# A change to a kernel

A Trainium2 kernel in Tile. Each change is traced through the code before it is run; then its result is given, and at the end why.

## The inputs

From the reference program:

~~~python
kernel_name = 'mk_gnn_ffn_d4_gnn_r16_bab3b4'
~~~

The reference program's inputs, by name, type and shape:

~~~text
x: float32 [625, 512]
src: int32 [20000]
dst: int32 [20000]
edge_attr_4: float32 [20000, 4]
edge_attr_8: float32 [20000, 8]
L0_gnn_W1: float32 [512, 512]
L0_gnn_b1: float32 [512]
L0_gnn_W2: float32 [512, 512]
L0_gnn_b2: float32 [512]
L0_ffn_Ws: float32 [512, 8]
L0_ffn_bs: float32 [8]
L0_ffn_W1: float32 [8, 512, 128]
L0_ffn_b1: float32 [8, 128]
L0_ffn_W2: float32 [8, 128, 512]
L0_ffn_b2: float32 [8, 512]
L1_gnn_W_up0: float32 [128, 128]
L1_gnn_W_up1: float32 [128, 128]
L1_gnn_W_mlp1: float32 [8, 64]
L1_gnn_W_mlp2: float32 [64, 64]
L1_gnn_W_mlp3: float32 [64, 64]
L1_gnn_W_mlp4: float32 [64, 512]
L1_gnn_W_out0: float32 [256, 128]
L1_gnn_W_out1: float32 [256, 128]
L1_ffn_W1: float32 [128, 512]
L1_ffn_b1: float32 [128]
L1_ffn_W2: float32 [128, 128]
L1_ffn_b2: float32 [128]
L1_ffn_W3: float32 [512, 128]
L1_ffn_b3: float32 [512]
L2_gnn_W: float32 [512, 1024]
L2_gnn_b: float32 [512]
L2_ffn_W_ih: float32 [4, 2048, 512]
L2_ffn_W_hh: float32 [4, 2048, 512]
L2_ffn_b_ih: float32 [4, 2048]
L2_ffn_b_hh: float32 [4, 2048]
L2_ffn_W_sel: float32 [4, 1536]
L2_ffn_b_sel: float32 [4]
L3_gnn_W_l: float32 [512, 512]
L3_gnn_b_l: float32 [512]
L3_gnn_W_r: float32 [512, 512]
L3_gnn_gamma: float32 [512]
L3_gnn_beta: float32 [512]
L3_ffn_w_q: float32 [512, 512]
L3_ffn_keys: float32 [8, 256, 2, 32]
L3_ffn_weight_down_embed: float32 [4096, 512]
L3_ffn_weight_up_embed: float32 [4096, 512]
~~~

## The kernel

This version passes the check below. Parts that the changes do not touch are left out, as marked.

~~~python
import math
from contextlib import ExitStack
import concourse.bass as bass
import concourse.tile as tile
from concourse import mybir
from concourse.bass import ds
from concourse.masks import make_identity
from concourse._compat import with_exitstack
F32 = mybir.dt.float32
BF16 = mybir.dt.bfloat16
F16 = mybir.dt.float16
I32 = mybir.dt.int32
# ... lines 13 to 18 left out
PE = mybir.EngineType.PE
DVE = mybir.EngineType.DVE
N = 625
# ... lines 22 to 28 left out
NG = EJ // EG
# ... lines 30 to 34 left out
def kernel_body(ctx: ExitStack, tc: tile.TileContext, a: dict, out: bass.AP):
    nc = tc.nc
    keep = ctx.enter_context(tc.tile_pool(name="keep", bufs=1))
    dram = ctx.enter_context(tc.tile_pool(name="dram", bufs=1, space=DRAM))
# ... lines 39 to 42 left out
    ident = keep.tile([128, 128], F32, name="ident")
    make_identity(nc, ident)
    ones = keep.tile([128, 128], F32, name="ones")
# ... lines 46 to 51 left out
    hall = adjm[:, 0:4 * N].rearrange("p (t b) -> p t b", b=4)
# ... lines 53 to 88 left out
    with tc.tile_pool(name="w0", bufs=1) as w0:
# ... lines 90 to 109 left out
        with tc.tile_pool(name="ab1", bufs=1) as ab1, tc.tile_pool(name="ab", bufs=4) as ab:
# ... lines 111 to 118 left out
            for o, w in HALVES:
                with tc.tile_pool(name="abps", bufs=1, space=PSUM) as abps:
                    acc = [abps.tile([P, w], F32, name=f"adj{i}") for i in range(NT)]
                    for j in range(EJ):
                        hs = ab.tile([P, N], F16, name="hs")
# ... lines 124 to 132 left out
        with tc.tile_pool(name="l0", bufs=1) as l0, tc.tile_pool(name="l0w", bufs=2) as l0w, \
                tc.tile_pool(name="l0ps", bufs=2, space=PSUM) as psum:
# ... lines 135 to 211 left out
    up = dram.tile([N, 512], F32, name="up")
    with tc.tile_pool(name="l1", bufs=1) as l1:
# ... lines 214 to 239 left out
        with tc.tile_pool(name="l1u", bufs=1) as l1u, tc.tile_pool(name="l1uw", bufs=2) as l1uw, \
                tc.tile_pool(name="l1ups", bufs=2, space=PSUM) as psum:
# ... lines 242 to 308 left out
        with tc.tile_pool(name="ed", bufs=1) as ed, \
# ... lines 310 to 324 left out
            with tc.tile_critical(), ExitStack() as sems:
                te, ac, ve, gp = nc.tensor, nc.scalar, nc.vector, nc.gpsimd
                h3w = h3T.rearrange("p g e -> p (g e)")
                def semaphore(name):
                    return sems.enter_context(nc.semaphore(f"l1_{name}"))
                def take(engine, sem, n):
                    engine.wait_ge(sem, n).then_inc(sem, -n)
                p2d_t, p2d_s, p2a, p2e, e2p, a2p, a2p_h, d2a, d2p, d2d, d2g, g2g, g2d_arm = (semaphore(n) for n in (
# ... lines 333 to 341 left out
                ve.sem_inc(d2g, EG)
                for v in range(EG):
                    gp.inc_swdge_sem([g2d[v]], [16], mode="add")
                for i in range(NT):
                    name, only, cur, end = loop(gp, "g", i)
                    nc.br(name, engines=only)
                    with nc.body(name, valid_engines=only):
                        j = gp.snap(cur, min_val=0, max_val=EJ - EG)
                        for v in range(EG):
                            gp.tensor_copy(who[:, v:v + 1], src_i[:, ds(j + v, 1)]).wait_op(
                                d2g, v + 1, "sem-ge").then_inc(g2g, 1)
                            take(gp, g2g, 1)
                            gp.inc_swdge_sem([g2d[v]], [16], mode="sub")
                            gp.sem_inc(g2d_arm, 1)
# ... lines 356 to 363 left out
                for i in range(NT):
                    name, only, cur, end = loop(ve, "d", i)
                    nc.br(name, engines=only)
                    with nc.body(name, valid_engines=only):
                        j = ve.snap(cur, min_val=0, max_val=EJ - EG)
                        for v in range(EG):
# ... lines 370 to 372 left out
                            ve.tensor_scalar(hot[b], nodes[:, tok(i)], dst_f[:, ds(j + v, 1)], None,
                                             ALU.is_equal).wait_op(p2d_s, v + 1, "sem-ge")
# ... lines 375 to 378 left out
                            ve.scalar_tensor_tensor(d2, se[v][:, 2, :], y[2], d1, ALU.mult,
                                                    ALU.add).wait_op(
                                d2d, 3 * v + 1, "sem-ge").then_inc(d2d, 1)
                            ve.tensor_tensor(
                                aw[b], tp[b][:, 0:256].rearrange("p (k v) -> p k v", k=2),
                                se[v][:, 0:1, :].to_broadcast([P, 2, 128]), ALU.mult).wait_op(
                                p2d_t, v + 1, "sem-ge").then_inc(d2a, 1)
                            ve.scalar_tensor_tensor(d3, se[v][:, 3, :], y[3], d2, ALU.mult,
                                                    ALU.add).wait_op(
                                d2d, 3 * v + 2, "sem-ge").then_inc(d2d, 1)
# ... lines 389 to 392 left out
                            ve.tensor_tensor(msg[b][1][:, 0, :], tp[b][:, 384:512], d3,
                                             ALU.mult).wait_op(
                                d2d, 3 * v + 3, "sem-ge").then_inc(d2p, 1)
# ... lines 396 to 402 left out
                ac.sem_inc(e2p, 2)
                for i in range(NT):
# ... lines 405 to 407 left out
                    with nc.body(name, valid_engines=only):
                        j = ac.snap(cur, min_val=0, max_val=EJ - EG)
                        for v in range(EG):
                            b = v % 2
                            if v == 0:
                                ac.copy(h3g, h3w[:, ds(ac.snap(cg, min_val=0,
                                                               max_val=(NG - 1) * 2 * P),
                                                       2 * P)]).then_inc(a2p_h, 1)
                            ac.wait_ge(p2a, v + 1)
                            for m in range(4):
                                last = ac.activation(msg[b][0][:, m, :], aw[b][:, min(m, 1), :],
                                                     AF.Copy, scale=ea4[:, m, ds(j + v, 1)])
                                if m == 0:
                                    last.wait_op(d2a, v + 1, "sem-ge")
# ... lines 422 to 428 left out
                    flat = [ms[k][:, i].rearrange("p m v -> p (m v)") for k in range(2)]
# ... lines 430 to 433 left out
                    ac.copy(flat[1][:, 128:512], acc[i % 2][1][:, 128:512]).then_inc(e2p, 1)
                def radial(v):
# ... lines 436 to 438 left out
                    if v == 0:
                        mm.wait_op(a2p_h, 1, "sem-ge")
                    mm.then_inc(p2d_t, 1)
                def sums(i, v, n):
                    for k in range(2):
# ... lines 444 to 446 left out
                        mm.wait_op(d2p if k else a2p, n, "sem-ge").then_inc(p2d_s if k else p2a, 1)
                te.sem_inc(p2d_s, 2)
                te.sem_inc(p2a, 2)
# ... lines 450 to 481 left out
        with tc.tile_pool(name="l1ow", bufs=2) as l1ow, \
                tc.tile_pool(name="l1ops", bufs=2, space=PSUM) as psum:
# ... lines 484 to 501 left out
    with tc.tile_pool(name="w2", bufs=1) as w2:
# ... lines 503 to 505 left out
        with tc.tile_pool(name="rk", bufs=1) as rk, tc.tile_pool(name="rkw", bufs=3) as rkw:
# ... lines 507 to 526 left out
            hs = rk.tile([128, N], F32, name="hs")
            layernorm(rkw, y0, x[0:1, 0:1, :], 1)
            with tc.tile_pool(name="rkps0", bufs=1, space=PSUM) as psum:
# ... lines 530 to 551 left out
            df, big = (rk.tile([128, steps], F32, name=n) for n in ("df", "big"))
            cnt = rk.tile([128, 1], F32, name="moved")
            flag = rk.tile([1, 1], I32, name="flag")
            with tc.tile_pool(name="rkps", bufs=1, space=PSUM) as psum:
# ... lines 556 to 558 left out
                with tc.tile_critical(), ExitStack() as sems:
                    te, ac, ve = nc.tensor, nc.scalar, nc.vector
                    three = [PE, mybir.EngineType.Activation, DVE]
                    class Channel:
                        def __init__(self, name, reader):
                            self.sem = sems.enter_context(nc.semaphore(name))
                            self.reader, self.n = reader, 0
                        def mark(self, ins):
                            ins.then_inc(self.sem, 1)
                            self.n += 1
                            return self, self.n
                    def after(ins, token):
                        return ins.wait_op(token[0].sem, token[1], "sem-ge") if token else ins
                    def wait(engine, token):
                        return engine.wait_ge(token[0].sem, token[1])
# ... lines 574 to 576 left out
                    a2p, p2a, p2d, d2a, a2d, d2p, d2d = channels
# ... lines 578 to 582 left out
                    with nc.body("rk_sweep", valid_engines=three):
                        ready = [None] * 3
                        for old, new in ((vs[0], vs[1]), (vs[1], vs[0])):
# ... lines 586 to 592 left out
                            for s in range(4):
# ... lines 594 to 623 left out
                                elif s == 3:
# ... lines 625 to 632 left out
                                    for ch in chunks:
# ... lines 634 to 637 left out
                                        ready[ch] = d2a.mark(wait(ve, t))
# ... lines 639 to 649 left out
                        d2p.mark(wait(ve, dd))
                        ready = d2a.mark(wait(ve, dd))
# ... lines 652 to 657 left out
            with tc.tile_pool(name="rkps2", bufs=2, space=PSUM) as psum:
# ... lines 659 to 674 left out
        with tc.tile_pool(name="l2", bufs=1) as l2, tc.tile_pool(name="l2w", bufs=2) as l2w, \
                tc.tile_pool(name="l2ps", bufs=2, space=PSUM) as psum:
# ... lines 677 to 697 left out
        with tc.tile_pool(name="gxk", bufs=1) as gxk:
            nT = gxk.tile([128, NC, N], F32, name="nT")
            with tc.tile_pool(name="gxn", bufs=1) as gxn, \
                    tc.tile_pool(name="gxps0", bufs=2, space=PSUM) as psum:
# ... lines 702 to 704 left out
            with tc.tile_pool(name="gxw", bufs=2) as gxw, \
                    tc.tile_pool(name="gxps", bufs=3, space=PSUM) as psum:
# ... lines 707 to 722 left out
                for cb in range(16):
# ... lines 724 to 727 left out
                    go = gxw.tile([128, N, 4], F32, name="go")
                    for b in range(4):
                        col = bi[:, cb * 4 + b:cb * 4 + b + 1]
                        for o, w in HALVES:
                            ps = psum.tile([128, w], F32, name="mm")
                            product(ps, [(wih[:, c, b * 128:(b + 1) * 128], nT[:, c, o:o + w])
                                         for c in range(NC)])
                            if o == 0:
                                nc.vector.tensor_scalar(go[:, o:o + w, b], ps, col, None, ALU.add)
# ... lines 737 to 743 stand in the diff
            nc.vector.memset(xr, 0.0)
            nc.sync.dma_start(xr[0:M], bass.AP(tensor=xl.tensor, offset=xl.offset + 8,
                                          ap=[[8 * LC, M], [1, 8 * LC]]))
            wsel = ls.tile([128, 8, 8], F32, name="wsel")
            nc.sync.dma_start(wsel, a["L2_ffn_W_selhc"])
# ... lines 749 to 758 stand in the diff
            nc.vector.memset(ff, 0.0)
            h = ls.tile([128, 4, M], F32, name="h")
            hm = ls.tile([128, 4, 4, M], F32, name="hm")
            col = {n: ls.tile([128, w], F32, name=n) for n, w in
# ... lines 763 to 765 left out
            mbx = ls.tile([128, 4, M], F32, name="mbx")
            hot_m = ls.tile([128, M], F32, name="hot_m")
            gm = ls.tile([128, 4, 4, 4, M], F32, name="gm")
            g2 = ls.tile([128, 2, 8 * M], F32, name="g2")
            gs = ls.tile([128, 16 * M], F32, name="gs")
# ... lines 771 to 795 stand in the diff
            px = psum.tile([128, 512], F32, name="px")
            for t in (pig, pf, po, px):
                nc.vector.memset(t, 0.0)
            zero = ls.tile([1, 512], BF16, name="zero")
            nc.vector.memset(zero, 0.0)
            g0 = ls.tile([128, 4, 4], F32, name="g0")
            nc.sync.dma_start(g0, gx[:, 0:4, 0, :])
            c0, h0 = ls.tile([128, 4], F32, name="c0"), ls.tile([128, 4], F32, name="h0")
            s3 = [ls.tile([128, 4], F32, name=f"s3{i}") for i in range(3)]
            nc.scalar.activation(s3[0], g0[:, 0, :], AF.Sigmoid)
            nc.scalar.activation(s3[1], g0[:, 1, :], AF.Tanh)
            nc.vector.tensor_tensor(c0, s3[0], s3[1], ALU.mult)
# ... lines 808 to 813 stand in the diff
            with tc.tile_critical(), ExitStack() as sems:
                def semaphore(name):
                    return sems.enter_context(nc.semaphore(f"ls_{name}"))
                def take(engine, sem, n):
                    engine.wait_ge(sem, n).then_inc(sem, -n)
# ... lines 819 to 827 stand in the diff
                    if half == 0:
                        engine.br_eq(go_on, 0, on_true=end, on_false=second)
                    else:
                        engine.br_ne(go_on, 0, on_true=first, on_false=end)
                te = nc.tensor
                at, left, any_r, hot_r, go_on, test = (te.alloc_register(f"ls_{n}") for n in (
# ... lines 834 to 854 left out
                def logits(of_h):
                    if not of_h:
                        step = te.snap(at, min_val=0, max_val=8 * (LC - 1))
                        te.matmul(pl, ident[:, 0:M], xr[:, ds(step, 8)], start=True, stop=False)
                    for k in range(4):
                        mm = te.matmul(pl, h[:, k, :] if of_h else cs[:, k, :],
                                       wsel[:, k + (0 if of_h else 4), :], start=False,
                                       stop=(of_h and k == 3))
                        if k == 0:
                            mm.wait_op(d2p_h if of_h else a2p, 1, "sem-ge")
                    return mm
                def new_hot(engine, hot, most, test):
                    engine.reg_mov(hot, 0)
                    for c, bit in ((1, 7), (2, 11), (3, 15)):
                        engine.reg_alu(test, most, bit, ALU.logical_shift_right)
                        engine.reg_alu(test, test, 1, ALU.bitwise_and)
# ... lines 871 to 877 stand in the diff
                    logits(False)
                    te.br("ls_h")
                with nc.body("ls_h", valid_engines=only):
# ... lines 881 to 883 left out
                    with nc.body(f"ls_go{c}", valid_engines=only):
                        te.br_eq(hot_r, c, on_true=f"ls_hot{c}", on_false=nxt)
                order = (2, 0, 3, 1)
# ... lines 887 to 894 stand in the diff
                        te.br_eq(any_r, none, on_true=f"ls_one{c}", on_false="ls_more")
                    with nc.body(f"ls_one{c}", valid_engines=only):
                        te.br(f"ls_rest{c}")
                with nc.body("ls_more", valid_engines=only):
                    others(True)
                    te.wait_ge(d2p_o, 1)
                    te.reg_alu(test, any_r, 15 << 4 * order[0], ALU.bitwise_and)
                    te.br_ne(test, 0, on_true=f"ls_add{order[0]}", on_false=f"ls_if{order[1]}")
                for i, c in enumerate(order):
                    nxt = f"ls_if{order[i + 1]}" if i < 2 else f"ls_add{order[3]}"
                    if 0 < i < 3:
                        with nc.body(f"ls_if{c}", valid_engines=only):
                            te.reg_alu(test, any_r, 15 << 4 * c, ALU.bitwise_and)
# ... lines 908 to 925 left out
                for c in (1, 0, 2, 3):
                    with nc.body(f"ls_rest{c}", valid_engines=only):
                        for dst, o in ((pf, 256), (po, 384)):
                            mms = gates(c, hm[:, c], dst, o, 128, range(4), True, True)
                            if o == 256:
                                mms[0].wait_op(d2p_o, 1, "sem-ge")
                            mms[-1].then_inc(p2d, 1)
                        te.br("ls_next")
                with nc.body("ls_next", valid_engines=only):
                    for sem in (d2p_h, d2p_m, d2p_f, d2p_o, a2p):
                        take(te, sem, 1)
                    te.reg_add(at, at, 8)
                    te.reg_add(left, left, -1)
                    te.br_eq(left, 1, on_true="ls_count", on_false="ls_near")
                with nc.body("ls_count", valid_engines=only):
# ... lines 941 to 946 stand in the diff
                    te.br_eq(left, 0, on_true="ls_chunk", on_false="ls_step")
                with nc.body("ls_chunk", valid_engines=only):
                    te.reg_mov(left, CH)
# ... lines 950 to 954 left out
                with nc.body("ls_wrap", valid_engines=only):
                    te.br_lt(at, 8 * LC, on_true="ls_mid", on_false="ls_pass")
                with nc.body("ls_mid", valid_engines=only):
                    logits(False)
                    te.reg_load(go_on, flag.bitcast(I32)).wait_op(d2p_h, 1, "sem-ge")
                    te.br_eq(go_on, 0, on_true="ls_end0", on_false="ls_h")
                with nc.body("ls_pass", valid_engines=only):
                    te.reg_mov(at, 0)
                    te.reg_load(go_on, flag.bitcast(I32)).wait_op(d2p_e, 1, "sem-ge")
                    take(te, d2p_e, 1)
# ... lines 965 to 967 left out
                    te.br("ls_end")
                with nc.body("ls_end1", valid_engines=only):
# ... lines 970 to 977 stand in the diff
                class Count:
                    n = 0
                def mark(ins):
                    ins.then_inc(d2d, 1)
                    Count.n += 1
                    return Count.n
                def after(ins, n, sem=None):
                    return ins.wait_op(sem or d2d, n, "sem-ge")
# ... lines 986 to 988 left out
                    return t.rearrange("p (g b r) -> p g b r", g=g, r=32)[:, :, :, 0:M]
                def hot_input(o, g):
                    r = ve.snap(ring_v, min_val=0, max_val=GW * 28 + 4 * (CH - 1)) + o * GW
                    return ringv[:, ds(r, g * GW)].rearrange(
                        "p (g m r b) -> p g r b m", g=g, m=M, b=4)[:, :, 0]
                for sem in (d2p_h, d2d, a2d):
                    ve.sem_inc(sem, 1)
# ... lines 996 to 1013 stand in the diff
                                     ALU.mult).then_inc(d2p_o, 1)
# ... lines 1015 to 1020 stand in the diff
                def last_gates(f_input, o_input):
                    n = mark(after(ve.transpose(col["tf"], pf[:, 0:128]), 4, p2d))
                    after(ve.tensor_tensor(gv(col["gf"], 1), tv(col["tf"], 1), f_input(), ALU.add),
                          n).then_inc(d2a, 1)
                    mark(after(ve.tensor_tensor(cc[:, 2:8 * M + 1:2], col["si"], col["tg"],
                                                ALU.mult), 2, a2d))
                    n = mark(after(ve.transpose(col["to"], po[:, 0:128]), 5, p2d))
                    ve.wait_ge(d2d, n)
                    after(ve.tensor_tensor_scan(cc[:, 0:8 * M], ff, cc[:, 1:8 * M + 1], 0.0,
                                                ALU.mult, ALU.add), 3, a2d).then_inc(d2a, 1)
                    ve.tensor_tensor(gv(col["go"], 1), tv(col["to"], 1), o_input(),
                                     ALU.add).then_inc(d2a, 1)
                with nc.body("ls_va", valid_engines=only_v):
# ... lines 1034 to 1037 left out
                    ve.sem_inc(d2d, begun + 10 - Count.n)
                    ve.br("ls_vt")
                with nc.body("ls_vo", valid_engines=only_v):
                    Count.n = begun
                    mark(ve.tensor_copy(hot_m, mbx.rearrange("p c m -> p (c m)")[:, ds(ve.snap(
                        hot_v, min_val=0, max_val=3) * M, M)]))
# ... lines 1044 to 1049 left out
                    ve.wait_ge(d2d, n)
                    n = mark(after(ve.transpose(col["txi"], px[:, 0:256]), 1, p2d_x))
                    after(ve.tensor_tensor(gv(col["gig"]), tv(col["txi"]), gv(col["ui"]), ALU.add),
                          n).then_inc(d2a, 1)
                    n = mark(ve.transpose(col["txf"], px[:, 256:512]))
                    ve.wait_ge(g2d, 2)
                    u = mark(after(ve.tensor_tensor(
                        gv(col["uf"]), tv(col["txf"]), gv(gs[:, 8 * M:16 * M]), ALU.add), n))
                    ve.wait_ge(d2d, u)
                    last_gates(lambda: gv(col["uf"][:, 0:4 * M], 1),
                               lambda: gv(col["uf"][:, 4 * M:8 * M], 1))
                    take(ve, p2d_x, 1)
# ... lines 1062 to 1071 stand in the diff
                    take(ve, p2d, 5)
# ... lines 1073 to 1079 stand in the diff
                    take(ve, s2d_e, 1)
# ... lines 1081 to 1089 stand in the diff
                    for sem in (d2g_e, d2s_e):
                        ve.sem_inc(sem, 1)
                    ve.reg_load(on_v, flag.bitcast(I32))
                    ve.reg_mov(left_v, CH)
                    most_of(ve, any_v, any_v)
# ... lines 1095 to 1103 stand in the diff
                    ve.reg_alu(ring_v, half_v, 16 * GW, ALU.mult)
                    ve.reg_alu(any_v, hot_v, 4 * GW, ALU.mult)
                    ve.reg_add(ring_v, ring_v, any_v)
                    take(ve, filled_v, 1)
                    ve.br_eq(t_v, LC, on_true="ls_pass_v", on_false="ls_go_v")
                with nc.body("ls_pass_v", valid_engines=only_v):
# ... lines 1110 to 1116 stand in the diff
                        n = mark(ve.tensor_copy(state_of[:, :, 0:1], first.unsqueeze(2)))
# ... lines 1118 to 1141 stand in the diff
                            d2a, 4 * u + 1, "sem-ge")
                        ac.activation(col["tg"], col["gig"][:, 4 * M:8 * M], AF.Tanh).then_inc(
                            a2d, 1)
                        ac.activation(ff[:, 1:8 * M:2], col["gf"], AF.Sigmoid).wait_op(
                            d2a, 4 * u + 2, "sem-ge").then_inc(a2d, 1)
                        ac.activation(col["tc"], cc[:, 1:8 * M + 1:2], AF.Tanh).wait_op(
                            d2a, 4 * u + 3, "sem-ge").then_inc(a2p, 1)
                        ac.activation(col["so"], col["go"], AF.Sigmoid).wait_op(
# ... lines 1150 to 1172 stand in the diff
                    with nc.body(f"ls_g{half}", valid_engines=only_g):
                        take(gp, filled, 1)
                        n = 0
                        for u in range(CH):
                            for g in range(2):
                                for q in range(2):
                                    ins = gp.tensor_tensor(
# ... lines 1180 to 1182 left out
                                        mbx.unsqueeze(2).to_broadcast([128, 4, 4, M]),
                                        ALU.mult)
                                    ins.wait_op(d2g, u + 1, "sem-ge").then_inc(g2g, 1)
                                gv = gm[:, :, 2 * g:2 * g + 2].rearrange(
                                    "p c g b m -> p c (g b m)")
                                gp.tensor_tensor(g2, gv[:, 0:2], gv[:, 2:4], ALU.add).wait_op(
                                    g2g, n + 2, "sem-ge").then_inc(g2g, 1)
                                gp.tensor_tensor(
# ... lines 1191 to 1214 stand in the diff
                        take(gp, d2g_e, 1)
                        gp.reg_load(on_g, flag.bitcast(I32)).then_inc(g2d_e, 1)
                        back(gp, on_g, half, "ls_g0", "ls_g1", "ls_gend")
                nc.switch_bb("ls_gend")
                sy = nc.sync
                on_s, next_s = sy.alloc_register("ls_on_s"), sy.alloc_register("ls_next_s")
                only_s = [mybir.EngineType.SP]
                gxv = gx[:, :, 1:N, :].rearrange("p c (m r) b -> p c m (r b)", m=M)
                def fill(half, r):
                    for c in range(16):
                        sy.dma_start(ring[:, half, c].rearrange("p m r b -> p m (r b)"),
                                     gxv[:, c, :, ds(r, 4 * CH)]).then_inc(landed, 16)
                    take(sy, landed, 16 * 16)
                    sy.sem_inc(filled, 1)
                    sy.sem_inc(filled_v, 1)
                sy.sem_inc(s2d_e, 1)
# ... lines 1231 to 1234 left out
                for half in (1, 0):
# ... lines 1236 to 1242 left out
                    with nc.body(f"ls_sw{half}", valid_engines=only_s):
                        take(sy, freed, 1)
                        take(sy, d2s_e, 1)
                        sy.reg_load(on_s, flag.bitcast(I32)).then_inc(s2d_e, 1)
                        back(sy, on_s, 1 - half, "ls_s1", "ls_s0", "ls_send")
                nc.switch_bb("ls_send")
    with tc.tile_pool(name="l3", bufs=1) as l3:
# ... lines 1250 to 1264 left out
        with tc.tile_pool(name="l3g", bufs=1) as l3g, tc.tile_pool(name="l3w", bufs=2) as l3w, \
                tc.tile_pool(name="l3ps", bufs=2, space=PSUM) as psum:
# ... lines 1267 to 1311 left out
        with tc.tile_pool(name="pr", bufs=1) as pr, tc.tile_pool(name="prw", bufs=2) as prw, \
                tc.tile_pool(name="prps", bufs=2, space=PSUM) as psum:
# ... lines 1314 to 1325 left out
            for t in range(NT):
# ... lines 1327 to 1332 left out
                for h in range(8):
# ... lines 1334 to 1352 left out
                    flat = sc.rearrange("p i j -> p (i j)")
# ... lines 1354 to 1369 left out
                pm = psum.tile([128, 2, P], F32, name="tr")
# ... lines 1371 to 1427 left out
~~~

## The check

Each version is built for the chip and then run in the instruction-level simulator with its race detector on. The run must end, and the outputs must be finite and agree with the reference within bounds. A version can fail by a data race, a semaphore race, a deadlock, NaN or inf, wrong values, a read of memory that it has not written, or a refusal by the build. The simulator fills memory that was never written with NaN and refuses most reads of bytes that still belong to an earlier tile. Tile gives a tile its slot at its first write; tiles of one tag take their slots in the order in which the code first writes them, while other ready work may be reordered; a deadlock over slots is found when the kernel is built.

## Change 1, to the kernel above

~~~diff
--- before.py
+++ after.py
@@ -737,7 +737,8 @@
                             else:
                                 nc.scalar.activation(go[:, o:o + w, b], ps, AF.Identity, bias=col)
                     nc.scalar.dma_start(gx[:, cb], go)
-        M, LC, CH = 8, (N - 1) // 8, 6
+        M, CH = 13, 4
+        LC = (N - 1) // M
         with tc.tile_pool(name="ls", bufs=1) as ls, \
                 tc.tile_pool(name="lsps", bufs=1, space=PSUM) as psum:
             xr = ls.tile([128, 8 * LC], F32, name="xr")
@@ -749,10 +750,11 @@
             ringv = ls.tile([128, 128 * M * CH + 4 * CH], F32, name="ring")
             ring = ringv[:, 0:128 * M * CH].rearrange("p (h c m r b) -> p h c m r b", h=2, c=16,
                                                       m=M, b=4)
-            NS = 2 * (LC // CH)
+            NS = LC // CH
             seen = ls.tile([128, NS * 8 * M], F32, name="seen")
-            nc.vector.memset(seen[:, 0:NS * 4 * M], 1e18)
-            nc.vector.memset(seen[:, NS * 4 * M:NS * 8 * M], -1e18)
+            nc.vector.memset(seen, 1e6)
+            now = ls.tile([128, 8 * M], F32, name="now")
+            nc.vector.memset(now, 2e6)
             cc = ls.tile([128, 8 * M + 1], F32, name="cc")
             cs = cc[:, 1:8 * M + 1].rearrange("p (k m two) -> p k m two", k=4, two=2)[:, :, :, 0]
             ff = ls.tile([128, 8 * M], F32, name="ff")
@@ -771,25 +773,42 @@
             mx = ls.tile([M, 8], F32, name="mx")
             ix = ls.tile([M, 8], U32, name="ix")
             ix_f = ls.tile([M, 1], F32, name="ix_f")
-            md = ls.tile([M, 4, M], F32, name="md")
+            mdv = ls.tile([M, 5 * M + 1], F32, name="md")
+            md = mdv[:, 0:4 * M].rearrange("p (c m) -> p c m", m=M)
+            nc.vector.memset(mdv, 0.0)
+            nc.vector.tensor_copy(mdv[:, 4 * M:5 * M], ident[0:M, 0:M])
+            nc.vector.tensor_copy(mdv[:, 5 * M:5 * M + 1], ident[0:M, 0:1])
             cells = ls.tile([1, 1], F32, name="cells")
-            wj = ls.tile([1, 4, M], F32, name="wj")
-            wtab = ls.tile([1, 4, 4, M], F32, name="wtab")
-            for c in range(4):
-                nc.vector.memset(wtab[:, :, c], 16.0 ** c + 2.0 ** 20)
-            for c in range(4):
-                nc.vector.memset(wtab[:, c, c], 2.0 ** 20)
-            wc = ls.tile([1, 4, M], F32, name="wc")
-            nc.vector.tensor_copy(wc, wtab[:, 0])
+            W1 = 5 * M + 1
+            wj = ls.tile([1, W1], F32, name="wj")
+            wtab = ls.tile([1, 4 * W1], F32, name="wtab")
+            nc.vector.memset(wtab, 0.0)
+            for g in range(4):
+                for c in range(4):
+                    if c != g:
+                        o = g * W1 + c * M
+                        nc.vector.memset(wtab[:, o:o + M], 16.0 ** c)
+                nc.vector.memset(wtab[:, (g + 1) * W1 - 1:(g + 1) * W1], 2.0 ** 23)
+            wc = ls.tile([1, W1], F32, name="wc")
+            nc.vector.tensor_copy(wc, wtab[:, 0:W1])
+            hs = ls.tile([128, 4, M], F32, name="hs")
+            nc.vector.memset(hs, 0.0)
             state = ls.tile([128, 2, 4, M], F32, name="state")
-            df, dq, ind = (ls.tile([128, 8 * M], F32, name=n) for n in ("df", "dq", "ind"))
+            df, dq, dr = (ls.tile([128, 8 * M], F32, name=n) for n in ("df", "dq", "dr"))
+            ind = ls.tile([128, M + 1], F32, name="ind")
+            nc.vector.memset(ind, 0.0)
+            awake = ls.tile([128, M], F32, name="awake")
+            nc.vector.memset(awake, 1.0)
             flag = ls.tile([1, 1], F32, name="flag")
             cell = ls.tile([M, 4, M], F32, name="cell")
             nc.gpsimd.iota(cell, pattern=[[1, 4], [0, M]], base=0, channel_multiplier=0,
                            allow_small_or_imprecise_dtypes=True)
             pl = psum.tile([M, 8], F32, name="pl")
-            mb = psum.tile([128, 4, M], F32, name="mb")
-            pcnt = psum.tile([1, 8 * M], F32, name="pcnt")
+            mbv = psum.tile([128, 5 * M + 1], F32, name="mb")
+            mb = mbv[:, 0:4 * M].rearrange("p (c m) -> p c m", m=M)
+            up = mbv[:, 4 * M:5 * M].bitcast(I32).unsqueeze(1).to_broadcast([128, 4, M])
+            pcnt = psum.tile([1, M + 1], F32, name="pcnt")
+            pm = psum.tile([M, 2], F32, name="pm")
             pig = psum.tile([128, 512], F32, name="pig")
             pf = psum.tile([128, 512], F32, name="pf")
             po = psum.tile([128, 512], F32, name="po")
@@ -808,6 +827,7 @@
             nc.scalar.activation(s3[1], c0, AF.Tanh)
             nc.scalar.activation(s3[2], g0[:, 3, :], AF.Sigmoid)
             nc.vector.tensor_tensor(h0, s3[1], s3[2], ALU.mult)
+            nc.gpsimd.memset(hall, 0.0)
             nc.vector.tensor_copy(hall[:, 0, :], h0)
             nc.vector.tensor_copy(cs, c0.unsqueeze(2).to_broadcast([128, 4, M]))
             nc.vector.tensor_copy(h, h0.unsqueeze(2).to_broadcast([128, 4, M]))
@@ -819,9 +839,9 @@
                 p2d, d2a, a2d, d2d, a2p, d2g, g2d, g2g, p2d_x = (semaphore(n) for n in (
                     "p2d", "d2a", "a2d", "d2d", "a2p", "d2g", "g2d", "g2g", "p2d_x"))
                 d2p_h, d2p_m, d2p_f, d2p_o = (semaphore(f"d2p_{n}") for n in "hmfo")
-                d2p_e, d2a_e, d2g_e, d2s_e, s2d_e, g2d_e, a2d_e, a2g_e, a2a_e, g2p_e = (
+                d2p_e, d2a_e, d2g_e, d2s_e, s2d_e, g2d_e, a2d_e, a2g_e, a2a_e, g2p_e, g2a_e = (
                     semaphore(f"{n}_e") for n in ("d2p", "d2a", "d2g", "d2s", "s2d", "g2d", "a2d",
-                                                  "a2g", "a2a", "g2p"))
+                                                  "a2g", "a2a", "g2p", "g2a"))
                 freed, filled, filled_v, landed = (semaphore(n) for n in (
                     "freed", "filled", "filled_v", "landed"))
                 def back(engine, go_on, half, first, second, end):
@@ -871,7 +891,7 @@
                         engine.reg_alu(test, test, c, ALU.mult)
                         engine.reg_add(hot, hot, test)
                 def most_of(engine, most, cells_r):
-                    engine.reg_alu(most, cells_r, 0x3333, ALU.add)
+                    engine.reg_alu(most, cells_r, (7 - M // 2) * 0x1111, ALU.add)
                     engine.reg_alu(most, most, 0x8888, ALU.bitwise_and)
                 te.br_ne(left, 0, on_true="ls_step", on_false="ls_end")
                 with nc.body("ls_step", valid_engines=only):
@@ -887,8 +907,7 @@
                 for c in (1, 0, 2, 3):
                     with nc.body(f"ls_hot{c}", valid_engines=only):
                         gates(c, h, pig, 0, 256, (0, 1), True, False)
-                        te.matmul(mb.rearrange("p c m -> p (c m)"), ones[0:M, :],
-                                  md.rearrange("p c m -> p (c m)"), start=True, stop=True).wait_op(
+                        te.matmul(mbv, ones[0:M, :], mdv, start=True, stop=True).wait_op(
                             d2p_m, 1, "sem-ge").then_inc(p2d, 1)
                         gates(c, h, pig, 0, 256, (2, 3), True, True)[-1].then_inc(p2d, 1)
                         te.reg_load(any_r, cells.bitcast(I32)).wait_op(d2p_f, 1, "sem-ge")
@@ -941,6 +960,9 @@
                     te.wait_ge(g2p_e, 1)
                     te.matmul(pcnt, ones[:, 0:1], ind, start=True, stop=True).wait_op(
                         d2p_h, 1, "sem-ge")
+                    for i in range(2):
+                        te.matmul(pm[:, i:i + 1], ind[:, i:i + M], ones[:, 0:1], start=True,
+                                  stop=True)
                     take(te, g2p_e, 1)
                     te.br("ls_near")
                 with nc.body("ls_near", valid_engines=only):
@@ -970,8 +992,8 @@
                     te.br("ls_end")
                 nc.switch_bb("ls_end")
                 ve = nc.vector
-                hot_v, on_v, t_v, left_v, any_v, half_v, ring_v = (
-                    ve.alloc_register(f"ls_v{n}") for n in range(7))
+                hot_v, on_v, t_v, left_v, any_v, half_v, ring_v, own_v, tp_v = (
+                    ve.alloc_register(f"ls_v{n}") for n in range(9))
                 only_v = [DVE]
                 hallv = hall[:, 1:N, :].rearrange("p (m r) b -> p r b m", m=M)
                 GW = M * CH * 4
@@ -996,18 +1018,23 @@
                 for r in (hot_v, t_v, half_v, ring_v):
                     ve.reg_mov(r, 0)
                 ve.reg_mov(on_v, 1)
+                ve.reg_mov(own_v, 1)
+                ve.reg_mov(tp_v, LC - 1)
                 ve.reg_mov(left_v, CH)
                 take(ve, filled_v, 1)
                 ve.br_ne(on_v, 0, on_true="ls_v", on_false="ls_vend")
+                def step_h(r):
+                    return hallv[:, ds(ve.snap(r, min_val=0, max_val=LC - 1), 1)].rearrange(
+                        "p r b m -> p (r b) m")
                 with nc.body("ls_v", valid_engines=only_v):
                     Count.n = 1
                     n = mark(after(ve.max(mx, pl), 1, p2d))
                     n = mark(after(ve.max_index(ix, mx, pl), n))
                     n = mark(after(ve.tensor_copy(ix_f, ix[:, 0:1]), n))
                     after(ve.scalar_tensor_tensor(
-                        md, cell, ix_f, ident[0:M, 0:M].unsqueeze(1).to_broadcast([M, 4, M]),
+                        md, cell, ix_f, mdv[:, 4 * M:5 * M].unsqueeze(1).to_broadcast([M, 4, M]),
                         ALU.is_equal, ALU.mult), n).then_inc(d2p_m, 1)
-                    after(ve.scalar_tensor_tensor(wj, mb[0:1], 1.0, wc, ALU.mult, ALU.mult,
+                    after(ve.scalar_tensor_tensor(wj, mbv[0:1], 1.0, wc, ALU.mult, ALU.mult,
                                                   accum_out=cells), 2, p2d).then_inc(d2p_f, 1)
                     ve.tensor_tensor(hm, h.unsqueeze(1).to_broadcast([128, 4, 4, M]),
                                      mb.unsqueeze(2).to_broadcast([128, 4, 4, M]),
@@ -1015,6 +1042,8 @@
                     take(ve, g2d, 2)
                     n = mark(ve.tensor_copy(mbx, mb))
                     ve.wait_ge(d2d, n).then_inc(d2g, 1)
+                    n = mark(ve.tensor_copy(step_h(tp_v), hs))
+                    mark(after(ve.tensor_copy(hs, step_h(t_v)), n))
                     ve.reg_load(any_v, cells.bitcast(I32))
                     ve.br_eq(any_v, none, on_true="ls_va", on_false="ls_vo")
                     begun = Count.n
@@ -1062,10 +1091,9 @@
                     assert Count.n == begun + 10, Count.n - begun
                     ve.br("ls_vt")
                 flat = [col[q].rearrange("p (b m) -> p b m", m=M) for q in ("so", "tc")]
-                def new_h(t):
+                def new_h():
                     after(ve.tensor_tensor(h, *flat, ALU.mult), 1, a2d).then_inc(d2p_h, 1)
-                    return ve.tensor_tensor(
-                        hallv[:, ds(t, 1)].rearrange("p r b m -> p (r b) m"), *flat, ALU.mult)
+                    return after(ve.copy_predicated(hs, up, h), 1, d2p_h)
                 with nc.body("ls_vt", valid_engines=only_v):
                     Count.n = begun + 10
                     take(ve, a2d, 3)
@@ -1073,7 +1101,7 @@
                     take(ve, d2d, Count.n)
                     ve.reg_add(ring_v, ring_v, 4)
                     ve.reg_add(left_v, left_v, -1)
-                    t = ve.snap(t_v, min_val=0, max_val=LC - 1)
+                    ve.reg_mov(tp_v, t_v)
                     ve.reg_add(t_v, t_v, 1)
                     ve.br_eq(left_v, 0, on_true="ls_vl", on_false="ls_vh")
                 with nc.body("ls_vl", valid_engines=only_v):
@@ -1081,9 +1109,15 @@
                     take(ve, g2d_e, 1)
                     take(ve, a2d_e, 1)
                     ve.tensor_reduce(flag, pcnt, AX.X, ALU.add)
+                    ve.scalar_tensor_tensor(
+                        mdv[:, 4 * M:5 * M],
+                        pm[:, ds(ve.snap(own_v, min_val=0, max_val=1), 1)].to_broadcast([M, M]),
+                        0.0, mdv[:, 4 * M:5 * M], ALU.is_gt, ALU.mult)
+                    ve.tensor_copy(awake, mbv[:, 4 * M:5 * M])
+                    ve.reg_mov(own_v, 1)
                     ve.br("ls_vh")
                 with nc.body("ls_vh", valid_engines=only_v):
-                    new_h(t).then_inc(d2d, 1)
+                    new_h().then_inc(d2d, 1)
                     ve.br_eq(left_v, 0, on_true="ls_chunk_v", on_false="ls_v")
                 with nc.body("ls_chunk_v", valid_engines=only_v):
                     ve.wait_ge(d2d, 1).then_inc(d2a_e, 1)
@@ -1095,9 +1129,7 @@
                     ve.br_eq(any_v, 0, on_true="ls_turn", on_false="ls_new_v")
                 with nc.body("ls_new_v", valid_engines=only_v):
                     new_hot(ve, hot_v, any_v, ring_v)
-                    ve.tensor_copy(wc.rearrange("p c m -> p (c m)"),
-                                   wtab.rearrange("p g c m -> p (g c m)")[:, ds(ve.snap(
-                                       hot_v, min_val=0, max_val=3) * (4 * M), 4 * M)])
+                    ve.tensor_copy(wc, wtab[:, ds(ve.snap(hot_v, min_val=0, max_val=3) * W1, W1)])
                     ve.br("ls_turn")
                 with nc.body("ls_turn", valid_engines=only_v):
                     ve.reg_alu(half_v, half_v, 1, ALU.bitwise_xor)
@@ -1110,7 +1142,8 @@
                     ve.wait_ge(a2d_e, 1)
                     Count.n = 1
                     for i, state_of in enumerate((h, cs)):
-                        n = mark(ve.tensor_copy(state[:, i], state_of))
+                        n = mark(ve.copy_predicated(state[:, i], up, state_of))
+                    n = mark(ve.tensor_copy(mdv[:, 4 * M:5 * M], ident[0:M, 0:M]))
                     ve.wait_ge(d2d, n)
                     for i, (state_of, first) in enumerate(((h, h0), (cs, c0))):
                         mark(ve.tensor_copy(state_of[:, :, 1:M], state[:, i, :, 0:M - 1]))
@@ -1118,24 +1151,19 @@
                     ve.wait_ge(d2d, n).then_inc(d2p_e, 1)
                     ve.sem_inc(d2d, 1 - n)
                     ve.reg_mov(t_v, 0)
+                    ve.reg_mov(own_v, 0)
                     ve.br("ls_go_v")
                 with nc.body("ls_go_v", valid_engines=only_v):
                     ve.br_ne(on_v, 0, on_true="ls_v", on_false="ls_vend")
                 nc.switch_bb("ls_vend")
+                ve.tensor_copy(step_h(tp_v), hs)
                 ac = nc.scalar
-                on_a, s_a, less_a = (ac.alloc_register(f"ls_a{n}") for n in range(3))
+                on_a = ac.alloc_register("ls_on_a")
                 only_a = [mybir.EngineType.Activation]
                 ac.sem_inc(a2p, 1)
                 ac.sem_inc(a2d_e, 1)
                 ac.sem_inc(a2g_e, 1)
-                ac.reg_mov(s_a, 0)
                 nc.br("ls_a", engines=only_a)
-                def turn(engine, s_r, less):
-                    engine.reg_add(s_r, s_r, 8 * M)
-                    engine.reg_alu(less, s_r, NS * 8 * M, ALU.is_lt)
-                    engine.reg_alu(s_r, s_r, less, ALU.mult)
-                def place(engine, s_r):
-                    return ds(engine.snap(s_r, min_val=0, max_val=(NS - 1) * 8 * M), 8 * M)
                 with nc.body("ls_a", valid_engines=only_a):
                     for u in range(CH):
                         ac.activation(col["si"], col["gig"][:, 0:4 * M], AF.Sigmoid).wait_op(
@@ -1150,23 +1178,22 @@
                             d2a, 4 * u + 4, "sem-ge").then_inc(a2d, 1)
                     take(ac, d2a, 4 * CH)
                     take(ac, d2a_e, 1)
-                    now = seen[:, place(ac, s_a)].rearrange("p (s k m) -> p s k m", s=2, m=M)
-                    ac.activation(now[:, 0], h, AF.Identity)
-                    ac.activation(now[:, 1], cs, AF.Identity).then_inc(a2a_e, 1)
+                    take(ac, g2a_e, 1)
+                    nv = now.rearrange("p (s k m) -> p s k m", s=2, m=M)
+                    ac.activation(nv[:, 0], h, AF.Identity)
+                    ac.activation(nv[:, 1], cs, AF.Identity).then_inc(a2a_e, 1)
                     ac.wait_ge(a2a_e, 1).then_inc(a2g_e, 1)
                     ac.sem_inc(a2d_e, 1)
                     take(ac, a2a_e, 1)
-                    turn(ac, s_a, less_a)
                     ac.reg_load(on_a, flag.bitcast(I32))
                     ac.br_ne(on_a, 0, on_true="ls_a", on_false="ls_aend")
                 nc.switch_bb("ls_aend")
                 gp = nc.gpsimd
-                on_g, s_g, o_g, less_g = (gp.alloc_register(f"ls_g{n}") for n in range(4))
+                on_g, s_g, less_g = (gp.alloc_register(f"ls_g{n}") for n in range(3))
                 only_g = [mybir.EngineType.Pool]
                 gp.sem_inc(g2d, 2)
                 gp.sem_inc(g2d_e, 1)
                 gp.reg_mov(s_g, (NS - 1) * 8 * M)
-                gp.reg_mov(o_g, (NS // 2 - 1) * 8 * M)
                 gp.reg_mov(on_g, 1)
                 gp.br_ne(on_g, 0, on_true="ls_g0", on_false="ls_gend")
                 for half in range(2):
@@ -1191,24 +1218,42 @@
                                     gs[:, g * 8 * M:(g + 1) * 8 * M], g2[:, 0], g2[:, 1],
                                     ALU.add).wait_op(g2g, n + 3, "sem-ge").then_inc(g2d, 1)
                                 n += 3
+                            old = seen[:, ds(gp.snap(s_g, min_val=0, max_val=(NS - 1) * 8 * M),
+                                             8 * M)] if u < 2 else None
+                            def tt(out, x, y, op, m=None):
+                                ins = gp.tensor_tensor(out, x, y, op)
+                                if m is not None:
+                                    ins.wait_op(g2g, m, "sem-ge")
+                                ins.then_inc(g2g, 1)
+                            awk = awake.unsqueeze(1).to_broadcast([128, 8, M])
                             if u == 0:
                                 take(gp, a2g_e, 1)
-                                now = seen[:, place(gp, s_g)]
-                                gp.tensor_tensor(df, now, seen[:, place(gp, o_g)],
-                                                 ALU.subtract).then_inc(g2g, 1)
-                                gp.tensor_tensor(dq, now, now, ALU.mult).then_inc(g2g, 1)
+                                tt(df, now, old, ALU.subtract)
+                                tt(dq, now, now, ALU.mult)
                                 gp.tensor_scalar(dq, dq, 2.0 ** -41, 2.0 ** -41, ALU.mult,
                                                  ALU.add).wait_op(g2g, n + 2, "sem-ge").then_inc(
                                     g2g, 1)
-                                gp.tensor_tensor(df, df, df, ALU.mult).then_inc(g2g, 1)
-                                gp.tensor_tensor(df, df, dq, ALU.subtract).wait_op(
-                                    g2g, n + 4, "sem-ge").then_inc(g2g, 1)
-                                gp.tensor_scalar(ind, df, 0.0, None, ALU.is_gt).wait_op(
+                                tt(df, df, df, ALU.mult)
+                                tt(df, df, dq, ALU.subtract, n + 4)
+                                gp.tensor_scalar(dq, df, 0.0, None, ALU.is_gt).wait_op(
                                     g2g, n + 5, "sem-ge").then_inc(g2g, 1)
-                                n += 6
+                                for i, w in enumerate((4 * M, 2 * M, M)):
+                                    tt(dq[:, 0:w], dq[:, 0:w], dq[:, w:2 * w], ALU.add, n + 6 + i)
+                                tt(ind[:, 1:M + 1], dq[:, 0:M], awake, ALU.mult, n + 9)
+                                n += 10
                                 gp.wait_ge(g2g, n).then_inc(g2p_e, 1)
-                                for r in (s_g, o_g):
-                                    turn(gp, r, less_g)
+                            if u == 1:
+                                dr3, old3, now3 = (t.rearrange("p (k m) -> p k m", m=M) for t in (
+                                    dr, old, now))
+                                tt(dr3, old3, awk, ALU.mult)
+                                tt(old, old, dr, ALU.subtract, n + 1)
+                                tt(dr3, now3, awk, ALU.mult, n + 2)
+                                tt(old, old, dr, ALU.add, n + 3)
+                                n += 4
+                                gp.wait_ge(g2g, n).then_inc(g2a_e, 1)
+                                gp.reg_add(s_g, s_g, 8 * M)
+                                gp.reg_alu(less_g, s_g, NS * 8 * M, ALU.is_lt)
+                                gp.reg_alu(s_g, s_g, less_g, ALU.mult)
                         gp.wait_ge(g2g, n).then_inc(g2g, -n)
                         gp.sem_inc(freed, 1)
                         take(gp, d2g, CH)
~~~

### Trace

1. Inventory of the diff.
- Constants: M 8→13, CH 6→4, LC = 624 // 13 = 48, NS = 12.
- `seen` becomes [128, 1248], filled with 1e6. `now` [128, 104] is new, filled with 2e6.
- `mdv` [13, 66] carries `md`, an "own" block (columns 52:65) and a constant column. `wj`, `wtab`, `wc` are 66 wide.
- New tiles: `hs`, `dr`, `awake`; `ind` becomes [128, 14]. PSUM: `mbv` [128, 66], `pcnt` [1, 14], new `pm` [13, 2].
- `hall` is zeroed on GpSimd. Semaphore `g2a_e` is new.
- The `most_of` constant changes. PE sends `mdv` through one matmul and adds two `pm` matmuls.
- DVE: registers `own_v` and `tp_v`, `step_h` copies, a predicated `new_h`, work in `ls_vl` and `ls_pass_v`, and a last store.
- ACT writes `now`. GpSimd does the per-lane test at u = 0 and updates `seen` at u = 1.

2. PSUM space. pl, mb, pcnt, pm, pig, pf, po and px take one padded bank each: 8 × 2 KiB = 16 KiB, the whole partition and no more. The ring grows from 6168 to 6672 floats, a small growth.

3. Cell counting. `mbv` row 0 holds lane counts, the own sums and, in column 65, the sum of `ident[0:M, 0:1]` = 1. `wtab` puts 16^c where c != g, zero on the own columns and 2^23 in column 65 ((g + 1)·66 − 1). The largest count part is 13·4096 = 53248, so the fp32 sum is exact. The old base was 8·2^20 = 2^23, so `none` can stay. The majority constant is (7 − 6)·0x1111: a nibble reaches 8 when the count is at least 7, and 13 + 1 = 14 does not carry. Correct.

4. `pm`. Both matmuls read `ind[:, i:i + M]`; i = 1 gives lane m's own movement and i = 0 gives lane m−1's, with column 0 zeroed by the memset. Each is a complete `start`/`stop` group in its own column, so the second one's clearing of written bits loses no partial sum. DVE reads `pm` in `ls_vl` after the last step's p2d counts, and the Trainium skill's TensorE page states that matmuls complete in program order. The next write has to pass the d2p_h wait on `pcnt`, which precedes it on PE. The read instruction has one PSUM input. Closed.

5. GpSimd at u = 0 with n = 6: df→7, dq→8, the scalar op waits 8→9, df·df→10, subtract waits 10→11, is_gt waits 11→12. The folds at widths 52, 26, 13 wait 12, 13, 14 and end at 15; `ind` waits 15→16. `n += 10` agrees. At u = 1 four ops wait n+1, n+2, n+3, and `n += 4` agrees.

6. Could ACT overwrite `now` while GpSimd reads it? `take(ac, g2a_e, 1)` follows `gp.wait_ge(g2g, n).then_inc(g2a_e, 1)`, one each per chunk. Could DVE overwrite `awake` during the u = 1 reads? In step 3 `take(ve, g2d, 2)` needs step 2's `gs` sums, issued after that g2g wait. Both are ordered.

7. Lane logic. In pass 1 `seen` (1e6) never matches, so every lane stays awake and `state`, which has no memset, is written whole by the first predicated copies. Slot 11 first receives 2e6, so the first chunk of pass 2 also counts as moved. The store at `tp_v` and load at `t_v` run 47/0, 0/1, …, 46/47, and the final store follows the loop. The first store writes zeros, from the memset `hs`. In `ls_v` the load waits for the store's count n, and its mark is collected by `take(ve, d2d, Count.n)`. `up` is fp32 1.0 or 0.0 read as integer bits: nonzero or zero. No wrong values on the intended order.

8. `new_h`. The product `h` is `.then_inc(d2p_h, 1)`, and the added line is `after(ve.copy_predicated(hs, up, h), 1, d2p_h)`. The wait is needed: `h` was just written on the same engine, and the Trainium skill's VectorE page says the DRAIN does not make such a read safe. Does `d2p_h >= 1` prove that this product has finished? PE consumes the semaphore in `ls_next`, by `take(te, sem, 1)`. The count is therefore 0 at the product only if PE's take for the same step has already run.

9. First trip. `ve.sem_inc(sem, 1)` starts d2p_h at 1. PE runs step 0, ends with the `ls_rest` matmuls (p2d reaches 5) and only then reaches `ls_next`, where it subtracts 1. On DVE p2d = 5 releases the `po` transpose and the `go` sum; d2a releases ACT's sigmoid; a2d releases the product. Nothing in that chain comes from PE after its take: the 5 comes from the last `ls_rest` matmul, before `ls_next`. `ls_near` only branches, and the next PE signal to DVE is for the logits of the new `h`, which need the new d2p_h. DVE's `take` lines in `ls_vt` concern a2d, p2d and d2d, and the ones in `ls_vl` have no PE count either.

10. Two orders are thus allowed. If PE takes first, the count goes 1→0, the product makes it 1, and the copy waits properly. If PE's take is late, the count is still 1 from the previous increment, so the copy's wait passes at once, before the product's increment. The copy may then read an old or half-written `h`. Every middle step repeats this with the previous step's `h` increment in place of the initial one.

11. Did the earlier code carry the same exposure? There the only printed waits on d2p_h were on PE, the engine that subtracts, so its own queue ordered take and wait. The old `new_h` recomputed the product from `flat` and needed no wait. The DVE wait on a semaphore drained elsewhere is new. Can PE drain too early instead? No: before `ls_next` of the next step it needs d2p_m, which DVE gives after the copy. The hole is one-sided but real.

12. Remaining: `own` in `mdv` is rewritten in `ls_vl` after the mb matmul reported p2d 2, and reset in `ls_pass_v` with its mark awaited. `mbv` is not rewritten until d2p_m of the next step, after the `up` and `awake` reads. The left-out lines 880 to 883 and 965 to 967 do not lie between the take and the copy on an ordinary step.

13. Weighing. Arithmetic, space and the other handshakes hold. The one fault found is the wait on d2p_h in `new_h`, which the previous increment can meet because PE's decrement is not ordered before it. In ordinary timing PE drains well before the product, so values would probably come out right; a detector that reasons over orders should report it at the first step. The forecast is a semaphore race, with some doubt about how strictly a negative increment is judged.

Verdict before the run: it fails with a semaphore race (chance of passing: 37 in 100).

### Result

The version failed with a semaphore race.

~~~text
SemaphoreRace: DVE (I-7224) waits for semaphore $133 ls_d2p_h >= 1 but is not ordered after PE (I-7085) (decremented it to 0), which can make it false again: on hardware the wait may pass before that, after it, or never.
~~~

## Trying a fix

Steps 8 to 10 found this fault: the copy_predicated in new_h is the DVE wait (I-7224) on ls_d2p_h >= 1, and the take in ls_next is PE's unordered decrement to 0 (I-7085). The copy needs a count that DVE alone raises and drains: d2d.

~~~diff
--- before.py
+++ after.py
@@ -1093,6 +1093,8 @@
                 flat = [col[q].rearrange("p (b m) -> p b m", m=M) for q in ("so", "tc")]
                 def new_h():
-                    after(ve.tensor_tensor(h, *flat, ALU.mult), 1, a2d).then_inc(d2p_h, 1)
-                    return after(ve.copy_predicated(hs, up, h), 1, d2p_h)
+                    after(ve.tensor_tensor(h, *flat, ALU.mult), 1, a2d).then_inc(d2d, 1)
+                    take(ve, d2d, 1)
+                    ve.sem_inc(d2p_h, 1)
+                    return ve.copy_predicated(hs, up, h)
                 with nc.body("ls_vt", valid_engines=only_v):
                     Count.n = begun + 10
~~~

The take in ls_vt leaves d2d at 0; the product makes it 1, the new take returns it to 0, and the copy restores the 1 that ls_v and ls_chunk_v expect. PE gets d2p_h only after the product has landed, once per step as before. The totals hold. The main risk is a second fault in the lane freezing or the pass change, which the early stop may have hidden. Chance of passing: 77 in 100.

The patched version passed the check.

The pass confirms the cause and the forecast's counts for `d2d`; the feared second fault did not appear. The patch cures the fault: the copy now waits for its own product, and the change stays whole. DVE now sends PE's signal after a wait for the product. That DVE alone moves `d2d` is read from the printed lines; the left-out lines could not be checked for it. The try says that the copy needs such a count; it is enough, but a count that another engine drains would serve too if the drain were ordered with the wait. The patched version was not run on a chip.

## Why change 1 failed

The rule comes from the message: a wait must be ordered with any decrement that could make it false again. Either the wait comes after the decrement, which is the order missing here, or the decrement comes after the wait. Before the change, PE did both the printed waits on `d2p_h` and the take, so its own queue ordered them, and `new_h` computed its second product from `flat` without reading `h` back.

On a chip an early pass would leave that read unprotected, but only if PE lags the whole DVE and ACT chain; not run.

The trace in hindsight. The trace's forecast was right. Steps 8 to 10 decided it. Step 11 rightly rules out the message's general "never" here, since in the printed lines PE's next take needs `d2p_m`, which DVE gives after the copy.

False: step 12, "left-out lines 880 to 883". The omitted lines are 881 to 883; 880 is the printed `with nc.body("ls_h", ...)`. Also false: step 1, "`wj`, `wtab`, `wc` are 66 wide". `wtab` is `[1, 4 * W1]`, 264 wide, and only each of its four blocks is 66. The GpSimd counts (16 at the end of u = 0), 1248, 6672 and 53248 recount correctly.

The failing run settles the doubt about a negative increment: the checker judges it. That values "would probably come out right" was not tested on the failing version; in the patched version they agreed with the reference, so the lane logic held under the check and no second fault showed.

To carry over. When a change adds a wait on an existing semaphore from an engine that does not do its decrement, check each decrement that could make the wait false again: either a signal sent after it reaches the waiter before the wait, or the decrement is itself ordered after the wait. Otherwise a leftover count can meet the wait, or the wait may never pass.
